# A change to a kernel

A Trainium2 kernel in raw Bass. Each change is traced through the code before it is run; then its result is given, and at the end why.

## The kernel

This version passes the check below. Parts that the changes do not touch are left out, as marked.

~~~python
from contextlib import ExitStack
import concourse.bass as bass
# ... lines 3 to 8 stand in the diff
RMAX = bass.bass_isa.ReduceOp.max
P = 128
D = 64
BT = 8
BE = BT * P
W = 64
SLOTS = 4
# ... lines 16 to 22 left out
        self.N, self.E, self.R0, self.R1 = n_nodes, n_edges, r0, r1
        self.NT = 2 * -(-n_nodes // (2 * P))
        self.NPAD = self.NT * P
# ... lines 26 to 28 left out
        self.ROUNDS = -(-self.NREAL // SLOTS)
        self.NB = self.ROUNDS * SLOTS
class Item:
    def __init__(self, i, k, slots, done, used):
        self.i, self.k, self.slots, self.done, self.used = i, k, slots, done, used
        self.slot, self.bank = k % slots, k % 2
        self.number = i * slots + k
    def exists(self, among=None):
        n = self.number
        return not isinstance(n, int) or (n >= 0 and (among is None or n < among))
    def first_use(self):
        return isinstance(self.number, int) and self.number < self.slots
    def count(self):
        return self.done + (self.k + 1)
    def slot_count(self, each):
# ... lines 44 to 55 stand in the diff
        done = eng.snap(j * sh.NB + (sh.NB - SLOTS))
        used = eng.snap(j * sh.ROUNDS + (sh.ROUNDS - 1))
        for k in range(SLOTS + drain):
            step(Item(sh.ROUNDS - 1, k, SLOTS, done, used))
        if at_end:
            at_end(j)
def each_tile(eng, sh, step, drain=0, peeled=1):
    last = sh.NT // 2 - 1
# ... lines 64 to 71 left out
def constants(nc, sem, m):
    s_zero, s_const = sem("ident_zeroed"), sem("constants_ready")
    with nc.Block() as block:
        @block.gpsimd
        def _(pool):
            nc.gpsimd.memset(m.ident[:, :], 0.0).then_inc(s_zero, 1)
            pool.wait_ge(s_zero, 1)
            nc.gpsimd.affine_select(out=m.ident[:, :], in_=m.ident[:, :], compare_op=ALU.not_equal, fill=1.0,
# ... lines 80 to 87 stand in the diff
    real_of = [min(n, sh.NREAL - 1 - g * P) for g, n in enumerate(rows_of)]
    loads_of = [4 * ((r > 0) + (n - r)) * 16 for n, r in zip(rows_of, real_of)]
# ... lines 90 to 95 stand in the diff
        def sb(name, shape, dt):
# ... lines 97 to 115 stand in the diff
                for g in range(NG):
                    n, real = rows_of[g], real_of[g]
                    if g:
                        sp.wait_ge(indexed, 4 * g)
                    for t, a in zip(raw, (src, dst, type0, type1)):
                        if real > 0:
                            sp.dma_start(t[0:real, :], a[g * P * BE:(g * P + real) * BE].rearrange(
                                "(b e) -> b e", e=BE)).then_inc(loaded, 16)
# ... lines 124 to 129 stand in the diff
                    for s in taken:
# ... lines 131 to 147 stand in the diff
                    n = rows_of[g]
                    arrived += loads_of[g]
# ... lines 150 to 156 stand in the diff
                    v.scalar_tensor_tensor(val[0:n, 1, :], r_dst, float(sh.R0), r_t0, ALU.mult, ALU.add
                                           ).then_inc(indexed, 1)
                    v.scalar_tensor_tensor(val[0:n, 2, :], r_src, float(sh.R1), r_t1, ALU.mult, ALU.add
# ... lines 160 to 176 stand in the diff
            @block.scalar
            def _(act):
                for g in range(NG):
                    for t in range(1, BT, 2):
                        take(act, nc.scalar.copy, g, t)
            @block.gpsimd
# ... lines 183 to 189 stand in the diff
                                        channel_multiplier=-BE).then_inc(masked, 1)
                pool.wait_ge(span_lane, 1)
                nc.gpsimd.partition_all_reduce(span_all[:, :], span1[:, :], P, RMAX).then_inc(span_all_ready, 1)
            @block.tensor
            def _(pe):
                for g in range(NG):
                    n = rows_of[g]
# ... lines 197 to 211 left out
def layernorm_relu(nc, sem, sh, name, h, x, scratch, x_dram=None, h_dram=None):
    cleared, loaded, made, root, kept = (sem(f"{name}_{x}") for x in ("cleared", "loaded", "made", "root", "kept"))
    with ExitStack() as local:
        def sb(what):
            return local.enter_context(nc.sbuf_tensor(f"{name}_{what}", [P, sh.NT], F32))
# ... lines 217 to 254 left out
def relation_table(nc, sem, sh, m, name, table, weights, n_rel, h=None, with_h=False, root=None, bias=None):
# ... lines 256 to 262 left out
    stored = [sem(f"{name}_stored{q}") for q in range(2)]
    n_w = 16 * (1 if root is None else 3)
    with ExitStack() as local:
        def sb(what, shape):
            return local.enter_context(nc.sbuf_tensor(f"{name}_{what}", shape, F32))
# ... lines 268 to 271 left out
        rows = sb("rows", [P, 2, n_rel, wide])
# ... lines 273 to 276 left out
        with nc.Block() as block:
# ... lines 278 to 283 left out
                def step(t):
                    sp.wait_ge(rows_ready, t.count())
                    if with_h:
                        sp.wait_ge(copies_ready, t.count())
                    sp.dma_start(table[bass.ds(t.number * P, P), :, :], rows[:, t.slot, :, :]
                                 ).then_inc(stored[t.slot], 16)
# ... lines 290 to 358 left out
            def _(dve):
                def step(t):
                    dve.wait_ge(projected, t.count())
                    if t.back(2).exists():
                        dve.wait_ge(stored[t.slot], t.back(2).slot_count(16))
                    for b in range(banks):
                        last = nc.vector.tensor_copy(
                            rows[:, t.slot, b * per_bank:(b + 1) * per_bank, off:wide],
                            ps_w[t.slot][b][:, 0:per_bank * D].rearrange("p (r o) -> p r o", o=D))
                    last.then_inc(rows_ready, 1)
                each_tile(dve, sh, step)
def hold(eng, m):
    eng.sem_inc(m.held)
def stage_tile(nc, pool, sh, m, t, slots, source, staged, used):
    if t.back(2).exists():
        pool.wait_ge(used, t.back(2).count())
        hold(pool, m)
    nc.gpsimd.tensor_copy(slots[:, t.slot, :], source).then_inc(staged, 1)
# ... lines 377 to 382 stand in the diff
    nc.vector.tensor_scalar(m.base_i[:, :], m.base_i[:, :], W, sh.N, ALU.add, ALU.min).then_inc(moved, 1)
    dve.wait_ge(moved, (j + 1) * 2)
def first_windows(nc, sem, m, name):
    spread = sem(f"{name}_windows")
    with nc.Block() as block:
        @block.sync
        def _(sp):
            sp.dma_start(m.base_f[:, :], m.base_f_dram.rearrange("b a -> (b a)").partition_broadcast(P)
                         ).then_inc(spread, 16)
            sp.dma_start(m.base_i[:, :], m.base_i_dram.rearrange("b a -> a b")).then_inc(spread, 16)
            sp.wait_ge(spread, 32)
def attention_edges(nc, sem, sh, m, table, edge_attr):
# ... lines 395 to 404 stand in the diff
    with ExitStack() as local:
        def sb(name, shape, dt=F32):
            return local.enter_context(nc.sbuf_tensor(name, shape, dt))
# ... lines 408 to 415 stand in the diff
        score = sb("score", [P, SLOTS, BT])
        wgt = sb("wgt", [P, SLOTS, BT, W])
        lane_max = sb("lane_max", [P, SLOTS, W])
        node_max = sb("node_max", [W, SLOTS])
# ... lines 420 to 465 stand in the diff
                v.memset(from_src[:, :, :, 0:D], 1.0).then_inc(cleared, 1)
                v.memset(run_max[:, :], NEG_START).then_inc(cleared, 1)
                v.memset(m.sums[:, :], 0.0).then_inc(cleared, 1)
                dve.wait_ge(cleared, 3)
                def window(b):
                    base = dve.value_load(m.base_i[0:1, bass.ds(b.number, 1)], min_val=0, max_val=sh.N)
# ... lines 472 to 485 stand in the diff
                    dve.wait_ge(tanh_ready, b.count())
                    dve.wait_ge(src_in[b.slot], b.slot_count(16 * BT))
                    e = edge[:, b.slot, :, :]
                    v.tensor_tensor(e, e, from_src[:, b.slot, :, 2 * D:3 * D], ALU.mult).then_inc(prod_ready, 1)
                    dve.wait_ge(prod_ready, b.count())
                    v.tensor_reduce(score[:, b.slot, :], e, AX.X, ALU.add).then_inc(score_ready, 1)
                    dve.wait_ge(score_ready, b.count())
                    dve.wait_ge(unlike_ready, b.count())
# ... lines 494 to 496 left out
                    v.tensor_reduce(lane_max[:, b.slot, :], wg.rearrange("p t w -> p w t"), AX.X, ALU.max
                                    ).then_inc(lane_max_ready, 1)
                def add_sums(b):
                    part = m.sums[:, window(b)]
                    if b.back(1).exists():
                        dve.wait_ge(added, b.back(1).count())
                    dve.wait_ge(scale_ready, b.count())
                    v.tensor_tensor(part, part, drop[:, b.slot, :], ALU.mult).then_inc(scaled, 1)
                    dve.wait_ge(scaled, b.count())
                    dve.wait_ge(summed, b.count())
                    v.tensor_tensor(part, part, ps_sum[b.bank][:, 0:W], ALU.add).then_inc(added, 1)
                def new_maximum(b):
                    part = run_max[:, window(b)]
# ... lines 510 to 516 stand in the diff
                                    ).then_inc(drop_ready, 1)
                    wg = wgt[:, b.slot, :, :]
                    v.tensor_tensor(wg, wg, new_max[:, b.slot, :].unsqueeze(1).to_broadcast(tiles), ALU.subtract
# ... lines 520 to 544 stand in the diff
                                             ).then_inc(weight_ready, 1)
# ... lines 546 to 583 stand in the diff
         "w_zero", "w_in", "w_turned", "w_ready", "staged", "turned", "den", "inv", "nb", "pair", "pair_turned",
         "pair_copied", "mixed", "leak", "kept", "half", "x"))
    with ExitStack() as local:
        def sb(name, shape):
            return local.enter_context(nc.sbuf_tensor(name, shape, F32))
        def psum(name):
            return [local.enter_context(nc.psum_tensor(f"{name}{q}", [P, 512], F32)) for q in range(2)]
# ... lines 591 to 638 left out
                def step(t):
                    a = t.back(1)
                    if a.exists(sh.NT):
                        act.wait_ge(pair_turned, a.count())
                        if a.back(2).exists():
                            act.wait_ge(mixed, a.back(2).count())
                        nc.scalar.copy(pair_t[:, a.slot, :], ps_p[a.slot][:, 0:P]).then_inc(pair_copied, 1)
                    b = t.back(2)
                    if b.exists():
                        act.wait_ge(mixed, b.count())
                        if b.back(2).exists():
                            act.wait_ge(kept, b.back(2).count())
                        nc.scalar.mul(leak[:, b.slot, :], ps_m[b.slot][:, 0:P], LEAK).then_inc(leak_ready, 1)
# ... lines 652 to 680 left out
                def step(t):
                    if t.exists(sh.NT):
                        neighbours(t)
                    if t.back(2).exists():
                        residual(t.back(2))
                each_tile(dve, sh, step, drain=2, peeled=2)
                dve.wait_ge(kept, sh.NT)
def relation_edges(nc, sem, sh, m, name, table):
    loaded = [sem(f"{name}_loaded{q}") for q in range(SLOTS)]
    src_in = [sem(f"{name}_src_in{q}") for q in range(SLOTS)]
    alike_ready, summed, added, moved = (sem(f"{name}_{x}") for x in (
        "alike", "summed", "added", "moved"))
    flat_table = table.rearrange("n r d -> (n r) d")
# ... lines 694 to 701 stand in the diff
        tiles = [P, BT, W]
        with nc.Block() as block:
            @block.sync
            def _(sp):
                def step(b):
                    if not b.first_use():
                        sp.wait_ge(summed, b.back(SLOTS).count())
# ... lines 709 to 723 stand in the diff
                            out=msg[:, b.slot, t, :], out_offset=None, in_=flat_table,
                            in_offset=bass.IndirectOffsetOnAxis(ap=rows[:, b.slot, 2, t:t + 1], axis=0)
                        ).then_inc(src_in[b.slot], 16)
                each_block(pool, sh, passes_of(pool, m), step,
                           at_end=lambda j: pool.wait_ge(summed, (j + 1) * sh.NB))
# ... lines 729 to 737 stand in the diff
                    base = dve.value_load(m.base_i[0:1, bass.ds(b.number, 1)], min_val=0, max_val=sh.N)
                    part = m.sums[0:D, bass.ds(base, W)]
                    if b.back(1).exists():
                        dve.wait_ge(added, b.back(1).count())
                    dve.wait_ge(summed, b.count())
                    nc.vector.tensor_tensor(part, part, ps_sum[b.bank][:, 0:W], ALU.add).then_inc(added, 1)
                def step(b):
                    if b.exists(sh.NB):
                        one_hot(b)
                    if b.back(1).exists():
                        add_sums(b.back(1))
                def end_of_pass(j):
                    next_windows(nc, dve, sh, m, moved, j)
# ... lines 751 to 753 left out
                def step(b):
                    pe.wait_ge(alike_ready, b.count())
                    pe.wait_ge(src_in[b.slot], b.slot_count(16 * BT))
                    if b.back(2).exists():
                        pe.wait_ge(added, b.back(2).count())
                    for t in range(BT):
                        last = nc.tensor.matmul(ps_sum[b.bank][:, 0:W], msg[:, b.slot, t, :], alike[:, b.slot, t, :],
                                                start=(t == 0), stop=(t == BT - 1))
                    last.then_inc(summed, 1)
                each_block(pe, sh, passes_of(pe, m), step)
def output(nc, sem, sh, m, x, out):
    staged, turned, ready, stored = (sem("out_" + x) for x in ("staged", "turned", "ready", "stored"))
    with ExitStack() as local:
        sums_tile = local.enter_context(nc.sbuf_tensor("sums_tile_out", [D, 2, P], F32))
        ps = [local.enter_context(nc.psum_tensor(f"out_ps{q}", [P, 512], F32)) for q in range(2)]
        with nc.Block() as block:
# ... lines 770 to 775 left out
                def step(t):
                    if t.back(2).exists():
                        pe.wait_ge(ready, t.back(2).count())
                    pe.wait_ge(staged, t.count())
                    hold(pe, m)
                    nc.tensor.transpose(ps[t.slot][:, 0:D], sums_tile[:, t.slot, :],
                                        m.ident[0:D, 0:D]).then_inc(turned, 1)
# ... lines 783 to 785 left out
                def step(t):
                    dve.wait_ge(turned, t.count())
                    xx = x[:, bass.ds(t.number, 1), :].rearrange("p a d -> p (a d)")
                    nc.vector.tensor_tensor(xx, xx, ps[t.slot][:, 0:D], ALU.add).then_inc(ready, 1)
                each_tile(dve, sh, step)
            @block.sync
            def _(sp):
                sp.wait_ge(ready, sh.NT)
                whole = sh.N // P
                sp.dma_start(out[0:whole * P, :].rearrange("(t p) d -> p t d", p=P), x[:, 0:whole, :]
                             ).then_inc(stored, 16)
                sp.dma_start(out[whole * P:sh.N, :], x[0:sh.N - whole * P, whole, :]).then_inc(stored, 16)
                sp.wait_ge(stored, 32)
class Shared:
    pass
def build(nc, x, src, dst, edge_attr, type0, type1, w_rel, fc1, fc2, w1, root1, b1, w2, root2, b2, out):
# ... lines 802 to 809 stand in the diff
    table1 = nc.dram_tensor("table1", (sh.NPAD, sh.R1, D), F32, kind="Internal").ap()
    h_dram = nc.dram_tensor("h0", (sh.NPAD, D), F32, kind="Internal").ap()
    with ExitStack() as ctx:
        def sem(name):
            return ctx.enter_context(nc.semaphore(name))
        def sb(name, shape, dt=F32):
# ... lines 816 to 823 stand in the diff
        with nc.sbuf_tensor("x_a", wide, F32) as x_a, nc.sbuf_tensor("h_a", wide, F32) as h_a, \
                nc.sbuf_tensor("sq_a", wide, F32) as sq_a:
            layernorm_relu(nc, sem, sh, "ln0", h_a, x_a, sq_a, x_dram=x, h_dram=h_dram)
            relation_table(nc, sem, sh, m, "tab0", table0, w_rel, sh.R0, h=h_a, with_h=True)
        m.sums = sb("sums", [P, sh.NWIN])
        attention_edges(nc, sem, sh, m, table0, edge_attr)
        x_b = sb("x_b", wide)
        with nc.sbuf_tensor("h_b", wide, F32) as h_b, nc.sbuf_tensor("sq_b", wide, F32) as sq_b:
# ... lines 832 to 870 left out
~~~

## The check

Each version is built for the chip and then run in the instruction-level simulator with its race detector on. The run must end, and the outputs must be finite and agree with the reference within bounds. A version can fail by a data race, a semaphore race, a deadlock, NaN or inf, wrong values, a read of memory that it has not written, or a refusal by the build. The simulator fills memory that was never written with NaN and refuses most reads of bytes that still belong to an earlier tile.

## Change 1, to the kernel above

~~~diff
--- before.py
+++ after.py
@@ -3,6 +3,7 @@
 from concourse import mybir
 F32 = mybir.dt.float32
 I32 = mybir.dt.int32
+BF16 = mybir.dt.bfloat16
 ALU = mybir.AluOpType
 ACT = mybir.ActivationFunctionType
 AX = mybir.AxisListType
@@ -44,12 +45,13 @@
         return (self.used + (self.k // self.slots + 1)) * each
     def back(self, lag):
         return Item(self.i, self.k - lag, self.slots, self.done, self.used)
-def each_block(eng, sh, passes, step, drain=0, at_end=None):
+def each_block(eng, sh, passes, step, drain=0, peeled=1, at_end=None):
     with eng.Fori(0, passes) as j:
-        done, used = eng.snap(j * sh.NB), eng.snap(j * sh.ROUNDS)
-        for k in range(SLOTS):
-            step(Item(0, k, SLOTS, done, used))
-        with eng.Fori(1, sh.ROUNDS - 1) as i:
+        for i in range(peeled):
+            done, used = eng.snap(j * sh.NB + i * SLOTS), eng.snap(j * sh.ROUNDS + i)
+            for k in range(SLOTS):
+                step(Item(i, k, SLOTS, done, used))
+        with eng.Fori(peeled, sh.ROUNDS - 1) as i:
             done, used = eng.snap(j * sh.NB + i * SLOTS), eng.snap(j * sh.ROUNDS + i)
             for k in range(SLOTS):
                 step(Item(i, k, SLOTS, done, used))
@@ -80,8 +82,11 @@
                                     base=0, pattern=[[-1, P]], channel_multiplier=1).then_inc(s_const, 1)
             nc.gpsimd.iota(m.iota[:, :], pattern=[[1, W]], base=0, channel_multiplier=0,
                            allow_small_or_imprecise_dtypes=True).then_inc(s_const, 1)
+            nc.gpsimd.iota(m.lane[:, :], pattern=[[0, 1]], base=0, channel_multiplier=1,
+                           allow_small_or_imprecise_dtypes=True).then_inc(s_const, 1)
             nc.gpsimd.memset(m.ones[:, :], 1.0).then_inc(s_const, 1)
-            pool.wait_ge(s_const, 3)
+            nc.gpsimd.memset(m.ones_bf[:, :], 1.0).then_inc(s_const, 1)
+            pool.wait_ge(s_const, 5)
 def edge_indices(nc, sem, sh, m, src, dst, type0, type1):
     NG = -(-sh.NB // P)
     rows_of = [min(P, sh.NB - g * P) for g in range(NG)]
@@ -90,6 +95,7 @@
     loaded, indexed, masked, turned = sem("idx_loaded"), sem("idx_made"), sem("idx_masked"), sem("idx_turned")
     taken = [sem("idx_taken_v"), sem("idx_taken_s")]
     stored, bounds, spans_ready = sem("idx_stored"), sem("idx_bounds"), sem("idx_spans")
+    near_ready = sem("idx_near")
     span_lane, span_all_ready, span_int, spread = (sem("idx_" + x) for x in (
         "span_lane", "span_all", "span_int", "spread"))
     with ExitStack() as local:
@@ -97,19 +103,21 @@
             return local.enter_context(nc.sbuf_tensor(name, shape, dt))
         raw = [sb(f"raw_{n}", [P, BE], I32) for n in ("src", "dst", "type0", "type1")]
         val = sb("val", [P, 4, BE], F32)
-        rows_i = sb("rows_i", [P, P, 3, BT], I32)
-        rows_d = sb("rows_d", [P, P, BT], F32)
-        bmin, bmax, span1, span_all = (sb(n, [P, 1], F32) for n in ("bmin", "bmax", "span1", "span_all"))
+        rows_i = sb("rows_i", [P, P, 4, BT], I32)
+        bmin, bmax = sb("bmin", [P, 1], F32), sb("bmax", [P, 1], F32)
+        span1, span_all = sb("span1", [P, 2], F32), sb("span_all", [P, 2], F32)
         bmin_i = sb("bmin_i", [P, 1], I32)
-        spans = sb("spans", [P, NG], F32)
+        spans = sb("spans", [P, 2, NG], F32)
+        tbase, tbase_i = sb("tbase", [P, BT], F32), sb("tbase_i", [P, BT], I32)
+        near, near_bf = sb("near", [P, BE], F32), sb("near_bf", [P, BE], BF16)
         ps = [local.enter_context(nc.psum_tensor(f"ps_turn{n}", [P, 4, P], F32)) for n in range(2)]
         def take(eng, copy, g, t):
             n = rows_of[g]
             eng.wait_ge(turned, BT * g + t + 1)
             if g:
-                eng.wait_ge(stored, 64 * g)
-            copy(rows_i[:, 0:n, :, t], ps[t % 2][:, 0:3, 0:n].rearrange("p a b -> p b a")).then_inc(taken[t % 2], 1)
-            copy(rows_d[:, 0:n, t], ps[t % 2][:, 3, 0:n]).then_inc(taken[t % 2], 1)
+                eng.wait_ge(stored, 80 * g)
+            copy(rows_i[:, 0:n, 0:3, t], ps[t % 2][:, 0:3, 0:n].rearrange("p a b -> p b a")).then_inc(taken[t % 2], 1)
+            copy(rows_i[:, 0:n, 3, t].bitcast(F32), ps[t % 2][:, 3, 0:n]).then_inc(taken[t % 2], 1)
         with nc.Block() as block:
             @block.sync
             def _(sp):
@@ -124,6 +132,9 @@
                         for row in range(real, n):
                             sp.dma_start(t[row:row + 1, :], a[sh.E - BE:sh.E].rearrange("(b e) -> b e", e=BE)
                                          ).then_inc(loaded, 16)
+                    sp.wait_ge(near_ready, 5 * (g + 1))
+                    sp.dma_start(m.near_dram[g * P:g * P + n, :], near_bf[0:n, :]).then_inc(stored, 16)
+                    sp.dma_start(m.near_base_dram[g * P:g * P + n, :], tbase_i[0:n, :]).then_inc(stored, 16)
                     sp.wait_ge(bounds, 2 * (g + 1))
                     sp.dma_start(m.base_i_dram[g * P:g * P + n, :], bmin_i[0:n, :]).then_inc(stored, 16)
                     sp.dma_start(m.base_f_dram[g * P:g * P + n, :], bmin[0:n, :]).then_inc(stored, 16)
@@ -131,17 +142,17 @@
                         sp.wait_ge(s, BT * (g + 1))
                     sp.dma_start(m.rows_dram[g * P:g * P + n, :, :].rearrange("b p c -> p b c"),
                                  rows_i[:, 0:n, :, :].rearrange("p b a t -> p b (a t)")).then_inc(stored, 16)
-                    sp.dma_start(m.dst_dram[g * P:g * P + n, :, :].rearrange("b p c -> p b c"),
-                                 rows_d[:, 0:n, :]).then_inc(stored, 16)
-                    sp.wait_ge(stored, 64 * (g + 1))
+                    sp.wait_ge(stored, 80 * (g + 1))
                 sp.dma_start(m.base_f[:, :], m.base_f_dram.rearrange("b a -> (b a)").partition_broadcast(P)
                              ).then_inc(spread, 16)
                 sp.dma_start(m.base_i[:, :], m.base_i_dram.rearrange("b a -> a b")).then_inc(spread, 16)
-                sp.wait_ge(spread, 32)
+                sp.dma_start(m.near_base[:, :], m.near_base_dram.rearrange("(a b) t -> a (b t)", a=1)
+                             ).then_inc(spread, 16)
+                sp.wait_ge(spread, 48)
             @block.vector
             def _(dve):
                 v = nc.vector
-                v.memset(spans[:, :], 0.0).then_inc(spans_ready, 1)
+                v.memset(spans[:, :, :], 0.0).then_inc(spans_ready, 1)
                 dve.wait_ge(spans_ready, 1)
                 arrived = 0
                 for g in range(NG):
@@ -150,7 +161,7 @@
                     dve.wait_ge(loaded, arrived)
                     if g:
                         dve.wait_ge(turned, BT * g)
-                        dve.wait_ge(stored, 64 * g)
+                        dve.wait_ge(stored, 80 * g)
                     r_src, r_dst, r_t0, r_t1 = (t[0:n, :] for t in raw)
                     v.scalar_tensor_tensor(val[0:n, 0, :], r_src, float(sh.R0), r_t0, ALU.mult, ALU.add
                                            ).then_inc(indexed, 1)
@@ -160,17 +171,31 @@
                                            ).then_inc(indexed, 1)
                     v.tensor_copy(val[0:n, 3, :], r_dst).then_inc(indexed, 1)
                     dve.wait_ge(indexed, 4 * (g + 1))
-                    v.tensor_reduce(bmin[0:n, :], val[0:n, 3, :], AX.X, ALU.min).then_inc(bounds, 1)
+                    v.tensor_reduce(tbase[0:n, :], val[0:n, 3, :].rearrange("b (t p) -> b t p", p=P), AX.X, ALU.min
+                                    ).then_inc(near_ready, 1)
                     v.tensor_reduce(bmax[0:n, :], val[0:n, 3, :], AX.X, ALU.max).then_inc(spans_ready, 1)
+                    dve.wait_ge(near_ready, 5 * g + 1)
+                    v.tensor_reduce(bmin[0:n, :], tbase[0:n, :], AX.X, ALU.min).then_inc(bounds, 1)
                     dve.wait_ge(bounds, 2 * g + 1)
                     v.tensor_copy(bmin_i[0:n, :], bmin[0:n, :]).then_inc(bounds, 1)
-                    dve.wait_ge(spans_ready, 2 + 2 * g)
-                    v.tensor_tensor(spans[0:n, g:g + 1], bmax[0:n, :], bmin[0:n, :], ALU.subtract
+                    v.tensor_scalar(tbase[0:n, :], tbase[0:n, :], float(sh.R0), float(sh.NPAD * sh.R0 - P),
+                                    ALU.mult, ALU.min).then_inc(near_ready, 1)
+                    dve.wait_ge(near_ready, 5 * g + 2)
+                    v.tensor_copy(tbase_i[0:n, :], tbase[0:n, :]).then_inc(near_ready, 1)
+                    v.tensor_tensor(near[0:n, :].rearrange("b (t p) -> b t p", p=P),
+                                    val[0:n, 1, :].rearrange("b (t p) -> b t p", p=P),
+                                    tbase[0:n, :].unsqueeze(2).to_broadcast([n, BT, P]), ALU.subtract
+                                    ).then_inc(near_ready, 1)
+                    dve.wait_ge(near_ready, 5 * g + 4)
+                    v.tensor_copy(near_bf[0:n, :], near[0:n, :]).then_inc(near_ready, 1)
+                    dve.wait_ge(spans_ready, 2 + 3 * g)
+                    v.tensor_tensor(spans[0:n, 0, g:g + 1], bmax[0:n, :], bmin[0:n, :], ALU.subtract
                                     ).then_inc(spans_ready, 1)
+                    v.tensor_reduce(spans[0:n, 1, g:g + 1], near[0:n, :], AX.X, ALU.max).then_inc(spans_ready, 1)
                     for t in range(0, BT, 2):
                         take(dve, v.tensor_copy, g, t)
-                dve.wait_ge(spans_ready, 1 + 2 * NG)
-                v.tensor_reduce(span1[:, :], spans[:, :], AX.X, ALU.max).then_inc(span_lane, 1)
+                dve.wait_ge(spans_ready, 1 + 3 * NG)
+                v.tensor_reduce(span1[:, :], spans[:, :, :], AX.X, ALU.max).then_inc(span_lane, 1)
                 dve.wait_ge(span_all_ready, 1)
                 v.tensor_copy(m.span_i[:, :], span_all[0:1, :]).then_inc(span_int, 1)
                 dve.wait_ge(span_int, 1)
@@ -183,7 +208,8 @@
             def _(pool):
                 g = NG - 1
                 pool.wait_ge(bounds, 2 * g + 1)
-                pool.wait_ge(spans_ready, 2 + 2 * g)
+                pool.wait_ge(spans_ready, 2 + 3 * g)
+                pool.wait_ge(near_ready, 5 * g + 1)
                 part = val[0:rows_of[g], 3, :]
                 nc.gpsimd.affine_select(out=part, in_=part, compare_op=ALU.is_ge, fill=-1.0,
                                         base=real_of[g] * BE - sh.OVERLAP, pattern=[[1, BE]],
@@ -377,6 +403,12 @@
 def passes_of(eng, m):
     span = eng.value_load(m.span_i[0:1, 0:1], min_val=0, max_val=m.max_span)
     return eng.snap(span // W + 1)
+def near_or_far(eng, m, program):
+    place = eng.value_load(m.span_i[0:1, 1:2], min_val=0, max_val=m.max_place)
+    with eng.If(place < P):
+        program(True)
+    with eng.Else():
+        program(False)
 def next_windows(nc, dve, sh, m, moved, j):
     nc.vector.tensor_scalar(m.base_f[:, :], m.base_f[:, :], float(W), float(sh.N), ALU.add, ALU.min
                             ).then_inc(moved, 1)
@@ -395,10 +427,11 @@
     loaded = [sem(f"att_loaded{q}") for q in range(SLOTS)]
     src_in = [sem(f"att_src_in{q}") for q in range(SLOTS)]
     dst_in = [sem(f"att_dst_in{q}") for q in range(SLOTS)]
-    (cleared, pre_ready, tanh_ready, prod_ready, score_ready, unlike_ready, masked_ready, lane_max_ready,
+    near_in = [sem(f"att_near_in{q}") for q in range(SLOTS)]
+    (cleared, place_spread, picked, dst_ready, pre_ready, tanh_ready, prod_ready, score_ready, unlike_ready, masked_ready, lane_max_ready,
      max_turned, node_max_ready, diag_ready, max_spread, new_max_ready, drop_ready, kept_ready, shifted_ready,
      weight_ready, scale_ready, summed, scaled, added, moved) = (sem("att_" + x) for x in (
-         "cleared", "pre", "tanh", "prod", "score", "unlike", "masked", "lane_max", "max_turned",
+         "cleared", "place_spread", "picked", "dst", "pre", "tanh", "prod", "score", "unlike", "masked", "lane_max", "max_turned",
          "node_max", "diag", "max_spread", "new_max", "drop", "kept", "shifted", "weight", "scale", "summed",
          "scaled", "added", "moved"))
     flat_table = table.rearrange("n r d -> (n r) d")
@@ -408,8 +441,10 @@
         def psum(name):
             return [local.enter_context(nc.psum_tensor(f"{name}{q}", [P, 512], F32)) for q in range(2)]
         run_max = sb("run_max", [P, sh.NWIN])
-        rows = sb("att_rows", [P, SLOTS, 3, BT], I32)
-        dst = sb("att_dst", [P, SLOTS, BT])
+        rows = sb("att_rows", [P, SLOTS, 4, BT], I32)
+        place = sb("att_place", [1, SLOTS, BE], BF16)
+        near = sb("att_near", [P, SLOTS, BT, D])
+        pick = sb("att_pick", [P, 2, BE])
         from_src = sb("from_src", [P, SLOTS, BT, 3 * D])
         from_dst = sb("from_dst", [P, SLOTS, BT, 2 * D])
         edge = sb("edge", [P, SLOTS, BT, D])
@@ -420,46 +455,60 @@
         diag = sb("diag", [W, SLOTS, W])
         new_max = sb("new_max", [P, SLOTS, W])
         drop = sb("drop", [P, SLOTS, W])
-        ps_turn, ps_spread, ps_sum = psum("ps_turn_"), psum("ps_spread_"), psum("ps_sum_")
+        ps_turn, ps_spread = (local.enter_context(nc.psum_tensor(n, [P, 512], F32)) for n in ("ps_turn", "ps_spread"))
+        ps_place = local.enter_context(nc.psum_tensor("ps_place", [P, BE], F32))
+        ps_sum, ps_dst = psum("ps_sum"), psum("ps_dst")
         tiles = [P, BT, W]
         with nc.Block() as block:
             @block.sync
             def _(sp):
-                def step(b):
-                    if not b.first_use():
-                        sp.wait_ge(masked_ready, b.back(SLOTS).count())
-                    sp.dma_start(rows[:, b.slot, :, :].rearrange("p a t -> p (a t)"),
-                                 m.rows_dram[bass.ds(b.number, 1), :, :].rearrange("b p c -> p (b c)")
-                                 ).then_inc(loaded[b.slot], 16)
-                    sp.dma_start(dst[:, b.slot, :], m.dst_dram[bass.ds(b.number, 1), :, :].rearrange(
-                        "b p c -> p (b c)")).then_inc(loaded[b.slot], 16)
-                    first = b.number * BE
-                    if isinstance(first, int):
-                        first = min(first, sh.E - BE)
-                    sp.dma_start(edge[:, b.slot, :, :], edge_attr[bass.ds(first, BE), :].rearrange(
-                        "(t p) d -> p t d", p=P)).then_inc(loaded[b.slot], 16)
-                each_block(sp, sh, passes_of(sp, m), step,
-                           at_end=lambda j: sp.wait_ge(masked_ready, (j + 1) * sh.NB))
+                def program(near_by):
+                    def step(b):
+                        if not b.first_use():
+                            sp.wait_ge(masked_ready, b.back(SLOTS).count())
+                        sp.dma_start(rows[:, b.slot, :, :].rearrange("p a t -> p (a t)"),
+                                     m.rows_dram[bass.ds(b.number, 1), :, :].rearrange("b p c -> p (b c)")
+                                     ).then_inc(loaded[b.slot], 16)
+                        first = b.number * BE
+                        if isinstance(first, int):
+                            first = min(first, sh.E - BE)
+                        sp.dma_start(edge[:, b.slot, :, :], edge_attr[bass.ds(first, BE), :].rearrange(
+                            "(t p) d -> p t d", p=P)).then_inc(loaded[b.slot], 16)
+                        if near_by:
+                            sp.dma_start(place[:, b.slot, :], m.near_dram[bass.ds(b.number, 1), :]
+                                         ).then_inc(near_in[b.slot], 16)
+                            _, bases = nc.values_load_multi_w_load_instructions(
+                                m.near_base[0:1, bass.ds(b.number * BT, BT)], engines=[mybir.EngineType.SP],
+                                min_val=0, max_val=sh.NPAD * sh.R0 - P)
+                            for t, base in enumerate(bases):
+                                sp.dma_start(near[:, b.slot, t, :], flat_table[bass.ds(base, P), D:2 * D]
+                                             ).then_inc(near_in[b.slot], 16)
+                    each_block(sp, sh, passes_of(sp, m), step,
+                               at_end=lambda j: sp.wait_ge(masked_ready, (j + 1) * sh.NB))
+                near_or_far(sp, m, program)
             @block.gpsimd
             def _(pool):
                 pool.wait_ge(cleared, 3)
-                def step(b):
-                    if not b.first_use():
-                        pool.wait_ge(summed, b.back(SLOTS).count())
-                    pool.wait_ge(loaded[b.slot], b.slot_count(48))
-                    hold(pool, m)
-                    for t in range(BT):
-                        nc.gpsimd.indirect_dma_start(
-                            out=from_dst[:, b.slot, t, :], out_offset=None, in_=flat_table,
-                            in_offset=bass.IndirectOffsetOnAxis(ap=rows[:, b.slot, 1, t:t + 1], axis=0)
-                        ).then_inc(dst_in[b.slot], 16)
-                    for t in range(BT):
-                        nc.gpsimd.indirect_dma_start(
-                            out=from_src[:, b.slot, t, D:3 * D], out_offset=None, in_=flat_table,
-                            in_offset=bass.IndirectOffsetOnAxis(ap=rows[:, b.slot, 0, t:t + 1], axis=0)
-                        ).then_inc(src_in[b.slot], 16)
-                each_block(pool, sh, passes_of(pool, m), step,
-                           at_end=lambda j: pool.wait_ge(summed, (j + 1) * sh.NB))
+                def program(near_by):
+                    def step(b):
+                        if not b.first_use():
+                            pool.wait_ge(summed, b.back(SLOTS).count())
+                        pool.wait_ge(loaded[b.slot], b.slot_count(32))
+                        hold(pool, m)
+                        if not near_by:
+                            for t in range(BT):
+                                nc.gpsimd.indirect_dma_start(
+                                    out=from_dst[:, b.slot, t, :], out_offset=None, in_=flat_table,
+                                    in_offset=bass.IndirectOffsetOnAxis(ap=rows[:, b.slot, 1, t:t + 1], axis=0)
+                                ).then_inc(dst_in[b.slot], 16)
+                        for t in range(BT):
+                            nc.gpsimd.indirect_dma_start(
+                                out=from_src[:, b.slot, t, D:3 * D], out_offset=None, in_=flat_table,
+                                in_offset=bass.IndirectOffsetOnAxis(ap=rows[:, b.slot, 0, t:t + 1], axis=0)
+                            ).then_inc(src_in[b.slot], 16)
+                    each_block(pool, sh, passes_of(pool, m), step,
+                               at_end=lambda j: pool.wait_ge(summed, (j + 1) * sh.NB))
+                near_or_far(pool, m, program)
             @block.vector
             def _(dve):
                 v = nc.vector
@@ -472,14 +521,14 @@
                     return bass.ds(base, W)
                 def node_maximum(b):
                     dve.wait_ge(max_turned, b.count())
-                    v.tensor_reduce(node_max[:, b.slot:b.slot + 1], ps_turn[b.bank][0:W, 0:P], AX.X, ALU.max
+                    v.tensor_reduce(node_max[:, b.slot:b.slot + 1], ps_turn[0:W, 0:P], AX.X, ALU.max
                                     ).then_inc(node_max_ready, 1)
                     dve.wait_ge(node_max_ready, b.count())
                     v.tensor_scalar(diag[:, b.slot, :], m.ident[0:W, 0:W], node_max[:, b.slot:b.slot + 1], None,
                                     ALU.mult).then_inc(diag_ready, 1)
                 def scores(b):
                     wg = wgt[:, b.slot, :, :]
-                    v.scalar_tensor_tensor(wg, dst[:, b.slot, :].unsqueeze(2).to_broadcast(tiles),
+                    v.scalar_tensor_tensor(wg, rows[:, b.slot, 3, :].bitcast(F32).unsqueeze(2).to_broadcast(tiles),
                                            m.base_f[:, bass.ds(b.number, 1)],
                                            m.iota[:, :].unsqueeze(1).to_broadcast(tiles),
                                            ALU.subtract, ALU.not_equal).then_inc(unlike_ready, 1)
@@ -510,7 +559,7 @@
                     if b.back(1).exists():
                         dve.wait_ge(kept_ready, b.back(1).count())
                     dve.wait_ge(max_spread, b.count())
-                    v.tensor_tensor(new_max[:, b.slot, :], part, ps_spread[b.bank][:, 0:W], ALU.max
+                    v.tensor_tensor(new_max[:, b.slot, :], part, ps_spread[:, 0:W], ALU.max
                                     ).then_inc(new_max_ready, 1)
                     dve.wait_ge(new_max_ready, b.count())
                     v.tensor_tensor(drop[:, b.slot, :], part, new_max[:, b.slot, :], ALU.subtract
@@ -520,25 +569,37 @@
                                     ).then_inc(shifted_ready, 1)
                     dve.wait_ge(drop_ready, b.count())
                     v.tensor_tensor(part, part, new_max[:, b.slot, :], ALU.max).then_inc(kept_ready, 1)
-                def before_tanh(b):
-                    dve.wait_ge(loaded[b.slot], b.slot_count(48))
+                def pick_rows(b):
+                    dve.wait_ge(place_spread, b.count())
+                    if b.back(2).exists():
+                        dve.wait_ge(dst_ready, b.back(2).count())
+                    v.tensor_scalar(pick[:, b.bank, :], ps_place[:, :], m.lane[:, 0:1], None, ALU.is_equal
+                                    ).then_inc(picked, 1)
+                def before_tanh_near(b):
+                    e = edge[:, b.slot, :, :]
+                    dve.wait_ge(loaded[b.slot], b.slot_count(32))
+                    dve.wait_ge(dst_ready, b.count())
+                    v.tensor_tensor(e, e, ps_dst[b.bank][:, :].rearrange("p (t d) -> p t d", d=D), ALU.add
+                                    ).then_inc(pre_ready, 1)
+                def before_tanh_far(b):
+                    e = edge[:, b.slot, :, :]
+                    dve.wait_ge(loaded[b.slot], b.slot_count(32))
                     dve.wait_ge(dst_in[b.slot], b.slot_count(16 * BT))
-                    e = edge[:, b.slot, :, :]
                     v.tensor_tensor(e, e, from_dst[:, b.slot, :, D:2 * D], ALU.add).then_inc(pre_ready, 1)
-                def is_real(b):
-                    return b.exists(sh.NB)
-                def step(b):
-                    for stage, lag in ((node_maximum, 2), (scores, 1), (add_sums, 3), (new_maximum, 2),
-                                       (before_tanh, 0)):
-                        if is_real(b.back(lag)):
-                            stage(b.back(lag))
-                def end_of_pass(j):
-                    next_windows(nc, dve, sh, m, moved, j)
-                each_block(dve, sh, passes_of(dve, m), step, drain=3, at_end=end_of_pass)
+                def program(near_by):
+                    stages = [(node_maximum, 3), (scores, 2), (add_sums, 4), (new_maximum, 3)]
+                    stages += [(before_tanh_near, 1), (pick_rows, 0)] if near_by else [(before_tanh_far, 1)]
+                    def step(b):
+                        for stage, lag in stages:
+                            if b.back(lag).exists(sh.NB):
+                                stage(b.back(lag))
+                    each_block(dve, sh, passes_of(dve, m), step, drain=4, peeled=2,
+                               at_end=lambda j: next_windows(nc, dve, sh, m, moved, j))
+                near_or_far(dve, m, program)
             @block.scalar
             def _(act):
                 def step(b):
-                    p = b.back(2)
+                    p = b.back(3)
                     if p.exists():
                         act.wait_ge(shifted_ready, p.count())
                         nc.scalar.activation(wgt[:, p.slot, :, :], wgt[:, p.slot, :, :], ACT.Exp
@@ -546,38 +607,63 @@
                         act.wait_ge(drop_ready, p.count())
                         nc.scalar.activation(drop[:, p.slot, :], drop[:, p.slot, :], ACT.Exp
                                              ).then_inc(scale_ready, 1)
-                    if b.exists(sh.NB):
-                        act.wait_ge(pre_ready, b.count())
-                        nc.scalar.activation(edge[:, b.slot, :, :], edge[:, b.slot, :, :], ACT.Tanh
+                    q = b.back(1)
+                    if q.exists(sh.NB):
+                        act.wait_ge(pre_ready, q.count())
+                        nc.scalar.activation(edge[:, q.slot, :, :], edge[:, q.slot, :, :], ACT.Tanh
                                              ).then_inc(tanh_ready, 1)
-                each_block(act, sh, passes_of(act, m), step, drain=2)
+                each_block(act, sh, passes_of(act, m), step, drain=3)
             @block.tensor
             def _(pe):
-                def step(b):
-                    p = b.back(2)
-                    if p.exists():
-                        pe.wait_ge(diag_ready, p.count())
-                        if p.back(2).exists():
-                            pe.wait_ge(new_max_ready, p.back(2).count())
-                        nc.tensor.matmul(ps_spread[p.bank][:, 0:W], m.ones[0:W, :], diag[:, p.slot, :],
-                                         start=True, stop=True).then_inc(max_spread, 1)
-                    q = b.back(1)
-                    if q.exists(sh.NB):
-                        pe.wait_ge(lane_max_ready, q.count())
-                        if q.back(2).exists():
-                            pe.wait_ge(node_max_ready, q.back(2).count())
-                        hold(pe, m)
-                        nc.tensor.transpose(ps_turn[q.bank][0:W, 0:P], lane_max[:, q.slot, :], m.ident[:, :]
-                                            ).then_inc(max_turned, 1)
-                    if p.exists():
-                        pe.wait_ge(weight_ready, p.count())
-                        if p.back(2).exists():
-                            pe.wait_ge(added, p.back(2).count())
-                        for t in range(BT):
-                            last = nc.tensor.matmul(ps_sum[p.bank][:, 0:W], from_src[:, p.slot, t, 0:2 * D],
-                                                    wgt[:, p.slot, t, :], start=(t == 0), stop=(t == BT - 1))
-                        last.then_inc(summed, 1)
-                each_block(pe, sh, passes_of(pe, m), step, drain=2)
+                def spread_places(b):
+                    pe.wait_ge(near_in[b.slot], b.slot_count(16 * (1 + BT)))
+                    if b.back(1).exists():
+                        pe.wait_ge(picked, b.back(1).count())
+                    half = BE // 2
+                    for n in range(2):
+                        last = nc.tensor.matmul(ps_place[:, n * half:(n + 1) * half], m.ones_bf[:, :],
+                                                place[:, b.slot, n * half:(n + 1) * half], start=True, stop=True)
+                    last.then_inc(place_spread, 1)
+                def spread_maxima(b):
+                    pe.wait_ge(diag_ready, b.count())
+                    if b.back(1).exists():
+                        pe.wait_ge(new_max_ready, b.back(1).count())
+                    nc.tensor.matmul(ps_spread[:, 0:W], m.ones[0:W, :], diag[:, b.slot, :], start=True, stop=True
+                                     ).then_inc(max_spread, 1)
+                def turn_maxima(b):
+                    pe.wait_ge(lane_max_ready, b.count())
+                    if b.back(1).exists():
+                        pe.wait_ge(node_max_ready, b.back(1).count())
+                    hold(pe, m)
+                    nc.tensor.transpose(ps_turn[0:W, 0:P], lane_max[:, b.slot, :], m.ident[:, :]
+                                        ).then_inc(max_turned, 1)
+                def sum_block(b):
+                    pe.wait_ge(weight_ready, b.count())
+                    if b.back(2).exists():
+                        pe.wait_ge(added, b.back(2).count())
+                    for t in range(BT):
+                        last = nc.tensor.matmul(ps_sum[b.bank][:, 0:W], from_src[:, b.slot, t, 0:2 * D],
+                                                wgt[:, b.slot, t, :], start=(t == 0), stop=(t == BT - 1))
+                    last.then_inc(summed, 1)
+                def pick_dst(b):
+                    pe.wait_ge(picked, b.count())
+                    if b.back(2).exists():
+                        pe.wait_ge(pre_ready, b.back(2).count())
+                    for t in range(BT):
+                        last = nc.tensor.matmul(ps_dst[b.bank][:, t * D:(t + 1) * D],
+                                                pick[:, b.bank, t * P:(t + 1) * P], near[:, b.slot, t, :],
+                                                start=True, stop=True)
+                    last.then_inc(dst_ready, 1)
+                def program(near_by):
+                    stages = [(spread_places, 0)] if near_by else []
+                    stages += [(spread_maxima, 3), (turn_maxima, 2), (sum_block, 3)]
+                    stages += [(pick_dst, 0)] if near_by else []
+                    def step(b):
+                        for stage, lag in stages:
+                            if b.back(lag).exists(sh.NB):
+                                stage(b.back(lag))
+                    each_block(pe, sh, passes_of(pe, m), step, drain=3, peeled=2)
+                near_or_far(pe, m, program)
 def attention_output(nc, sem, sh, m, x, h, fc1, fc2):
     (w_zero, w_in, w_turned, w_ready, staged, turned, den_ready, inv_ready, nb_ready, pair_ready, pair_turned, pair_copied,
      mixed, leak_ready, kept, half_ready, x_ready) = (sem("out0_" + x) for x in (
@@ -694,8 +780,7 @@
     with ExitStack() as local:
         def sb(what, shape, dt=F32):
             return local.enter_context(nc.sbuf_tensor(f"{name}_{what}", shape, dt))
-        rows = sb("rows", [P, SLOTS, 3, BT], I32)
-        dst = sb("dst", [P, SLOTS, BT])
+        rows = sb("rows", [P, SLOTS, 4, BT], I32)
         msg = sb("msg", [P, SLOTS, BT, D])
         alike = sb("alike", [P, SLOTS, BT, W])
         ps_sum = [local.enter_context(nc.psum_tensor(f"{name}_ps{q}", [D, 512], F32)) for q in range(2)]
@@ -709,15 +794,13 @@
                     sp.dma_start(rows[:, b.slot, :, :].rearrange("p a t -> p (a t)"),
                                  m.rows_dram[bass.ds(b.number, 1), :, :].rearrange("b p c -> p (b c)")
                                  ).then_inc(loaded[b.slot], 16)
-                    sp.dma_start(dst[:, b.slot, :], m.dst_dram[bass.ds(b.number, 1), :, :].rearrange(
-                        "b p c -> p (b c)")).then_inc(loaded[b.slot], 16)
                 each_block(sp, sh, passes_of(sp, m), step, at_end=lambda j: sp.wait_ge(summed, (j + 1) * sh.NB))
             @block.gpsimd
             def _(pool):
                 def step(b):
                     if not b.first_use():
                         pool.wait_ge(summed, b.back(SLOTS).count())
-                    pool.wait_ge(loaded[b.slot], b.slot_count(32))
+                    pool.wait_ge(loaded[b.slot], b.slot_count(16))
                     hold(pool, m)
                     for t in range(BT):
                         nc.gpsimd.indirect_dma_start(
@@ -729,9 +812,9 @@
             @block.vector
             def _(dve):
                 def one_hot(b):
-                    dve.wait_ge(loaded[b.slot], b.slot_count(32))
+                    dve.wait_ge(loaded[b.slot], b.slot_count(16))
                     nc.vector.scalar_tensor_tensor(
-                        alike[:, b.slot, :, :], dst[:, b.slot, :].unsqueeze(2).to_broadcast(tiles),
+                        alike[:, b.slot, :, :], rows[:, b.slot, 3, :].bitcast(F32).unsqueeze(2).to_broadcast(tiles),
                         m.base_f[:, bass.ds(b.number, 1)], m.iota[:, :].unsqueeze(1).to_broadcast(tiles),
                         ALU.subtract, ALU.is_equal).then_inc(alike_ready, 1)
                 def add_sums(b):
@@ -802,8 +885,10 @@
     sh = Shapes(x.shape[0], src.shape[0], w_rel.shape[0], w1.shape[0])
     m = Shared()
     m.max_span = sh.N - 1
-    m.rows_dram = nc.dram_tensor("edge_rows", (sh.NB, P, 3 * BT), I32, kind="Internal").ap()
-    m.dst_dram = nc.dram_tensor("edge_dst", (sh.NB, P, BT), F32, kind="Internal").ap()
+    m.max_place = sh.N * sh.R0
+    m.rows_dram = nc.dram_tensor("edge_rows", (sh.NB, P, 4 * BT), I32, kind="Internal").ap()
+    m.near_dram = nc.dram_tensor("edge_near", (sh.NB, BE), BF16, kind="Internal").ap()
+    m.near_base_dram = nc.dram_tensor("near_base_int", (sh.NB, BT), I32, kind="Internal").ap()
     m.base_i_dram = nc.dram_tensor("base_int", (sh.NB, 1), I32, kind="Internal").ap()
     m.base_f_dram = nc.dram_tensor("base_float", (sh.NB, 1), F32, kind="Internal").ap()
     table0 = nc.dram_tensor("table0", (sh.NPAD, sh.R0, 2 * D), F32, kind="Internal").ap()
@@ -816,8 +901,10 @@
             return ctx.enter_context(nc.sbuf_tensor(name, shape, dt))
         m.held = sem("held")
         m.ident, m.ones, m.iota = sb("ident", [P, P]), sb("ones", [P, P]), sb("iota", [P, W])
+        m.lane, m.ones_bf = sb("lane", [P, 1]), sb("ones_bf", [1, P], BF16)
         m.base_i, m.base_f = sb("base_i", [1, sh.NB], I32), sb("base_f", [P, sh.NB])
-        m.span_i = sb("span_i", [1, 1], I32)
+        m.span_i = sb("span_i", [1, 2], I32)
+        m.near_base = sb("near_base", [1, sh.NB * BT], I32)
         wide = [P, sh.NT, D]
         constants(nc, sem, m)
         edge_indices(nc, sem, sh, m, src, dst, type0, type1)
~~~

### Trace

1. The diff, hunk by hunk.
- `each_block` gains `peeled`.
- `constants`: new `m.lane` and `m.ones_bf`; `s_const` goes to 5.
- `edge_indices`: new `near_ready`, `tbase`, `tbase_i`, `near`, `near_bf`. `rows_i` gains plane 3 and `rows_d` goes. `stored` counts 80 a group, `spread` 48, `spans_ready` 3 a group. The GpSimd select gains a wait.
- `near_or_far`: an If/Else on `span_i[0,1]`.
- `attention_edges`: new `near_in`, `place_spread`, `picked`, `dst_ready`; SBUF `place`, `near`, `pick`; single `ps_turn` and `ps_spread`; new `ps_place`, `ps_dst`; new stage lags; `loaded` counts 32.
- `relation_edges`: `dst` read from plane 3 of `rows`; `loaded` counts 16.
- `build`: new DRAM tensors, `span_i` is [1,2], new `near_base`.

2. Counts in `edge_indices`. `s_const` gets select, two iotas and two memsets: 5. Stores per group are near, near_base, base_i, base_f and rows: 5 × 16 = 80, as waited. `near_ready` gets the `tbase` reduce (1), the scale (2), `tbase_i` (3), `near` (4) and `near_bf` (5). `spans_ready` gets the memset, then `bmax` and two `spans` writes: 1 + 3·NG. `taken` still gets two increments for each of four t, 8 = BT. Every count agrees with its wait.

3. Reads after writes on VectorE. `bmin` follows `wait_ge(near_ready, 5g+1)`. The in-place scale of `tbase` follows `wait_ge(bounds, 2g+1)`, so the `bmin` reduce has finished reading it. `tbase_i` and `near` follow 5g+2. `near_bf` and the reduce of `near` follow 5g+4. For g = 1, `wait_ge(stored, 80)` covers the stores that read `near_bf` and `tbase_i`, and since `near_bf` increment 5 precedes its store, `near` is free of that reader too. The `spans` reduce of `near` in group 0 precedes the `take` copies whose increments gate the `rows` store; group 1 writes `near` only after that.

4. The select on `val[:,3,:]`. Its VectorE readers are now the `tbase` reduce and the `bmax` reduce. For g = NG−1 the lines `wait_ge(near_ready, 5g+1)` and `wait_ge(spans_ready, 2+3g)` cover both. With NG = 2 that is 6 and 5: memset 1, group 0 three, `bmax` of group 1 the fifth. Closed.

5. Which branch. `near = dst·R0 + type0 − tbase` is at least 0, since `tbase` is at most the tile minimum times R0. The near branch needs every place below 128. Integers up to 256 are exact in bf16, so `place` is exact there. With R0 = 10 the destinations of a tile of 128 edges must differ by less than 13. The inputs are not printed, so both branches are traced.

6. PSUM space in `attention_edges`: `ps_turn` 1 bank, `ps_spread` 1, `ps_place` [128,1024] fp32 = 4 KiB = 2, `ps_sum` 2, `ps_dst` 2. The total is 8 banks, 16384 bytes, exactly the limit. Each `ps_place` matmul writes 512 columns, one bank. The Trainium skill, "Advanced Engine Details and Errata", says trn2 can read several banks in one instruction, which `pick_rows` does. It has one PSUM input and an SBUF pointer scalar. SBUF growth per partition from the tensors of `attention_edges` itself: `place` 8 KiB, `near` 8 KiB, `pick` 8 KiB; the total, with `near_base` from `build`, cannot be formed without N and E.

7. `back()` across rounds. `dve` has `peeled=2`, lag 4, and `add_sums` looks back one more. In the dynamic loop i ≥ 2, so the number is at least 8 − 5 = 3. On `pe`, `sum_block` at lag 3 with `back(2)` reaches 3 as well. On `act`, `peeled=1` and lag 3 give 4 − 3 = 1. Drain: `dve` reaches k = 7, `add_sums` block NB−1; `pe` k = 6 at lag 3, likewise. On `act`, `p.exists()` at k = 6 gives NB−1, and `q.exists(sh.NB)` guards the Tanh. All blocks are served once.

8. Deadlock, near branch. DVE step s: node_max(s−3), scores(s−2), add_sums(s−4), new_max(s−3), before_tanh(s−1), pick(s). PE step s: places(s), spread(s−3), turn(s−2), sum(s−3), pick_dst(s). ACT step s: exp(s−3), tanh(s−1).
- places(s) needs SP step s, which waits `masked_ready` of s−4, given in DVE step s−2.
- new_max(s−3) needs spread(s−3), which follows places(s) and diag(s−3); places needs picked(s−1), from DVE step s−1.
- scores(s−2) needs tanh(s−2), ACT step s−1, and `src_in(s−2)`; GpSimd waits `summed` of s−6, PE step s−3.
- sum(s−3) needs exp(s−3) after new_max(s−3), and added(s−5) from DVE step s−1.
- pick_dst(s) needs pick(s), which needs places(s) and dst_ready(s−2).
No cycle forms; the far branch has a subset of these edges.

9. Slot reuse. SP step b rewrites `rows`, `edge`, `place`, `near` of block b−4 after `masked_ready(b−4)`. The increment of `masked_ready` is in lines 494 to 496, left out; it lies after the printed waits on `tanh_ready`, `src_in`, `score_ready` and `unlike_ready`. Is `near(b−4)` still read? tanh(b−4) follows `pre_ready`, which follows `wait_ge(dst_ready, ...)`, which fires on the last `pick_dst` matmul. The Trainium skill, "TensorE: Matmul & The Clock Gate", states that matmuls complete in program order. `place(b−4)` is read before `place_spread`, which precedes `picked` and `dst_ready`. Plane 3 of `rows` is read by the `unlike_ready` instruction, waited before the mask. `scores(b)` has no `loaded` wait, but `before_tanh(b)` waits for 32 one step earlier on the same engine.

10. `wgt`, `drop`, `diag`. scores(b) at step b+2 rewrites `wgt` of b−4, read by sum(b−4) in PE step b−1. `add_sums(b−4)` waited `summed(b−4)` in DVE step b, two steps before. `drop(b)` is written in step b+3; `add_sums(b−4)` read it in step b and waited `scaled`. `diag(b−4)` is covered by the `max_spread` wait of new_max(b−4). `from_dst` in the far branch is rewritten after `summed(b−4)`, far past `pre_ready`.

11. PSUM banks. `ps_turn`: PE waits `node_max_ready(b−1)`. `ps_spread`: `new_max_ready(b−1)`. `ps_place`: `picked(b−1)`. `ps_dst[bank]`: `pre_ready(b−2)`. `pick[bank]`: `dst_ready(b−2)`. The eight `start=True` matmuls into one `ps_dst` bank clear bits only and write disjoint columns without accumulating, so data stands. Each reader waits on its producer's count.

12. Semaphore counts and pass ends. `near_in[slot]` gets 1 + 8 DMAs, 144, as waited, and is reused only after `masked_ready(b−4)`. At pass end SP waits all of `masked_ready`, GpSimd all of `summed`. PE starts pass j+1 with no back waits, but places(0) needs SP, hence masked(NB−1), after picked(NB−1); the other PE stages need DVE in pass j+1, after its drain. In `relation_edges` `rows(b−4)` is rewritten after `summed(b−4)`, which follows `alike_ready` and `src_in`.

13. Values. `pick[p,e]` is 1 where place equals p, and `near[p]` is row tbase+p, columns D:2D, so `ps_dst[e]` is row dst·R0+type0, matching `from_dst[..., D:2D]`. The clamp NPAD·R0 − 128 keeps rows in the table; padded node rows enter with weight 0 and need to be finite, and their writers are left out. Plane 3 carries fp32 bits through I32 DMAs unchanged.

14. Weighing. No printed line gives a certain fault. The riskiest new access is SP's rewrite of `near` and `place`, closed by `sp.wait_ge(masked_ready, b.back(SLOTS).count())` through `dve.wait_ge(dst_ready, b.count())`. Remaining risks are the build of eight register loads with dynamic DMAs inside If and Fori, and padded table rows. The forecast is a pass.

Verdict before the run: it passes the check (chance of passing: 62 in 100).

### Result

The version passed the check.

## Why change 1 passed

A near version failed with a data race:

~~~text
PsumBankConflict: PSUM bank conflict (core 0): DVE READ(ps_small0) and the earlier PE WRITE(ps_small0) both use PSUM bank 0, partitions 0-31, and nothing orders them: the earlier instruction is PE instruction #477 and engine DVE is only synchronized with PE instructions through #465.
Prior Instruction I-6341 :  PE Matmult out=[dt.float32@ps_small0_set:[[512, 64], [1, 128]]] in=[dt.float32@ident_set:[[128, 128], [1, 128]], dt.float32@lane_max_set+128:[[256, 128], [1, 64]]] start_tensor_calc=True stop_tensor_calc=True is_transpose=True tile_size=(128, 64) tile_position=(0, 0)  update:S[att_max_turned]++1
[cut]
~~~

From that version to this one (the hunks that bear on the fault; 2 others are left out):

~~~diff
--- before.py
+++ after.py
@@ -456,10 +456,7 @@
         new_max = sb("new_max", [P, SLOTS, W])
         drop = sb("drop", [P, SLOTS, W])
-        ps_small = psum("ps_small")
-        ps_turn = [b[0:W, 0:P] for b in ps_small]
-        ps_spread = [b[:, P:P + W] for b in ps_small]
-        ps_sum = [b[:, P + W:P + 2 * W] for b in ps_small]
-        ps_dst = psum("ps_dst")
-        ps_place = [local.enter_context(nc.psum_tensor(f"ps_place{q}", [P, BE], F32)) for q in range(2)]
+        ps_turn, ps_spread = (local.enter_context(nc.psum_tensor(n, [P, 512], F32)) for n in ("ps_turn", "ps_spread"))
+        ps_place = local.enter_context(nc.psum_tensor("ps_place", [P, BE], F32))
+        ps_sum, ps_dst = psum("ps_sum"), psum("ps_dst")
         tiles = [P, BT, W]
         with nc.Block() as block:
@@ -525,5 +522,5 @@
                 def node_maximum(b):
                     dve.wait_ge(max_turned, b.count())
-                    v.tensor_reduce(node_max[:, b.slot:b.slot + 1], ps_turn[b.bank], AX.X, ALU.max
+                    v.tensor_reduce(node_max[:, b.slot:b.slot + 1], ps_turn[0:W, 0:P], AX.X, ALU.max
                                     ).then_inc(node_max_ready, 1)
                     dve.wait_ge(node_max_ready, b.count())
@@ -557,5 +554,5 @@
                     dve.wait_ge(scaled, b.count())
                     dve.wait_ge(summed, b.count())
-                    v.tensor_tensor(part, part, ps_sum[b.bank], ALU.add).then_inc(added, 1)
+                    v.tensor_tensor(part, part, ps_sum[b.bank][:, 0:W], ALU.add).then_inc(added, 1)
                 def new_maximum(b):
                     part = run_max[:, window(b)]
@@ -563,5 +560,5 @@
                         dve.wait_ge(kept_ready, b.back(1).count())
                     dve.wait_ge(max_spread, b.count())
-                    v.tensor_tensor(new_max[:, b.slot, :], part, ps_spread[b.bank], ALU.max
+                    v.tensor_tensor(new_max[:, b.slot, :], part, ps_spread[:, 0:W], ALU.max
                                     ).then_inc(new_max_ready, 1)
                     dve.wait_ge(new_max_ready, b.count())
@@ -621,23 +618,23 @@
                 def spread_places(b):
                     pe.wait_ge(near_in[b.slot], b.slot_count(16 * (1 + BT)))
-                    if b.back(2).exists():
-                        pe.wait_ge(picked, b.back(2).count())
+                    if b.back(1).exists():
+                        pe.wait_ge(picked, b.back(1).count())
                     half = BE // 2
                     for n in range(2):
-                        last = nc.tensor.matmul(ps_place[b.bank][:, n * half:(n + 1) * half], m.ones_bf[:, :],
+                        last = nc.tensor.matmul(ps_place[:, n * half:(n + 1) * half], m.ones_bf[:, :],
                                                 place[:, b.slot, n * half:(n + 1) * half], start=True, stop=True)
                     last.then_inc(place_spread, 1)
                 def spread_maxima(b):
                     pe.wait_ge(diag_ready, b.count())
-                    if b.back(2).exists():
-                        pe.wait_ge(new_max_ready, b.back(2).count())
-                    nc.tensor.matmul(ps_spread[b.bank], m.ones[0:W, :], diag[:, b.slot, :], start=True, stop=True
+                    if b.back(1).exists():
+                        pe.wait_ge(new_max_ready, b.back(1).count())
+                    nc.tensor.matmul(ps_spread[:, 0:W], m.ones[0:W, :], diag[:, b.slot, :], start=True, stop=True
                                      ).then_inc(max_spread, 1)
                 def turn_maxima(b):
                     pe.wait_ge(lane_max_ready, b.count())
-                    if b.back(2).exists():
-                        pe.wait_ge(node_max_ready, b.back(2).count())
+                    if b.back(1).exists():
+                        pe.wait_ge(node_max_ready, b.back(1).count())
                     hold(pe, m)
-                    nc.tensor.transpose(ps_turn[b.bank], lane_max[:, b.slot, :], m.ident[:, :]
+                    nc.tensor.transpose(ps_turn[0:W, 0:P], lane_max[:, b.slot, :], m.ident[:, :]
                                         ).then_inc(max_turned, 1)
                 def sum_block(b):
~~~

The weak point is PSUM: the change adds `ps_place` and `ps_dst`, and the five names fill all 8 banks (1 + 1 + 2 + 2 + 2). The Trainium skill, "PSUM — Partial Sum Buffer", gives the rule: two engines may not touch one bank and 32-partition quadrant at once, even at different columns.

The near version reached 8 banks by cutting `ps_turn`, `ps_spread` and `ps_sum` out of `ps_small` by column. Its waits, such as `node_max_ready` of `b.back(2)`, are counted on each region's own reader and do not cover a VectorE read of another region that comes after the counted increment. The message names the transpose of `lane_max` into `ps_small0` as the write; the VectorE read is likely the `ps_sum` add in `add_sums`. If the lags match this version, VectorE step s reads `ps_sum` of block s−4 with `summed` as its only wait on TensorE, while TensorE step s transposes block s−2, the same parity and bank.

This version gives each role its own tensor and halves the buffering of `ps_turn`, `ps_spread` and `ps_place`, while `ps_sum` and `ps_dst` stay pairs. The single buffers are then kept by `pe.wait_ge(node_max_ready, b.back(1).count())`, `pe.wait_ge(new_max_ready, b.back(1).count())` and `pe.wait_ge(picked, b.back(1).count())`. The kernel before the change had separate `ps_turn_`, `ps_spread_` and `ps_sum_` pairs, so `back(2)` sufficed. The chip is not run.

The trace in hindsight. Steps 6 and 11 decided it: 8 banks, one role per tensor, each rewrite behind its reader's count. Step 8 is false in its last clause: the far branch is not a subset of the near edges, since `before_tanh_far` waits on `dst_in`, which the near branch never does. That edge forms no cycle, because GpSimd issues the gathers of block s−1 after `summed` of s−5, given in TensorE step s−2. Step 14 named the rewrite of `near` and `place` as riskiest; the near version's failure points to the PSUM layout instead. Step 9 rested on the left-out increment of `masked_ready`, step 13 on the left-out writers of the padded table rows, and step 5 could not tell the branch. The pass settles that the register loads and dynamic DMAs inside If and Fori build. It does not show which branch ran; the branch not taken is built but not run.

To carry over. When a change adds PSUM buffers to a pipelined raw Bass stage, list for each bank every TensorE writer and every VectorE or ScalarE reader and check that waits order them by bank, not by column range; where a double buffer shrinks to one, check that the writer is ordered after the reader of `back(1)`, no longer only of `back(2)`.
